# A change to a kernel

A Trainium2 kernel in raw Bass. Each change is traced through the code before it is run; then its result is given, and at the end why.

## The inputs

From the reference program:

~~~python
kernel_name = 'mk_adaln_d1_jaxref_r8_2d99ca'
_drawn_inputs = setup_inputs
def setup_inputs(seed: int=0):
    np.random.seed(seed)
    _w = jnp.asarray
    def _L0_attn_setup():
        import jax, jax.numpy as jnp
        import numpy as np
        B, S, D = (2, 256, 128)
        H = 16
        DK = 128
        DV = 128
        EPS = 1e-05
        key = jax.random.key(seed)
        k1, k2, k3, k4 = jax.random.split(key, 4)
        x = jax.random.normal(k1, (B, S, D), dtype=jnp.float32)
        Wq = jax.random.normal(k2, (DK, D), dtype=jnp.float32) * 0.02
        Wk = jax.random.normal(k3, (DK, D), dtype=jnp.float32) * 0.02
        Wv = jax.random.normal(k4, (DV, D), dtype=jnp.float32) * 0.02
        return {'x': x, 'Wq': Wq, 'Wk': Wk, 'Wv': Wv}
    _L0_attn_in = _L0_attn_setup()
    def _L0_ffn_setup():
        import jax, jax.numpy as jnp
        import numpy as np
        B, S, D, H, E, K = (2, 256, 128, 256, 8, 2)
        key = jax.random.key(seed)
        ks = jax.random.split(key, 8)
        s_in = 1.0 / np.sqrt(D)
        s_hid = 1.0 / np.sqrt(H)
        return {'x': jax.random.normal(ks[0], (B, S, D), dtype=jnp.float32), 'w1': jax.random.normal(ks[1], (E, D, H), dtype=jnp.float32) * s_in, 'b1': jax.random.normal(ks[2], (E, H), dtype=jnp.float32) * 0.01, 'w2': jax.random.normal(ks[3], (E, D, H), dtype=jnp.float32) * s_in, 'b2': jax.random.normal(ks[4], (E, H), dtype=jnp.float32) * 0.01, 'w3': jax.random.normal(ks[5], (E, H, D), dtype=jnp.float32) * s_hid, 'b3': jax.random.normal(ks[6], (E, D), dtype=jnp.float32) * 0.01, 'gate_w': jax.random.normal(ks[7], (D, E), dtype=jnp.float32) * s_in}
    _L0_ffn_in = _L0_ffn_setup()
    _L0_c = _w((lambda *s: np.random.randn(*s).astype(np.float32) * 0.05)(16, 128))
    _L0_wmod = _w((lambda *s: np.random.randn(*s).astype(np.float32) * 0.05)(128, 6 * 128) * 128 ** (-0.5))
    _d = {'L0_attn_x': _L0_attn_in['x'], 'L0_attn_Wq': _L0_attn_in['Wq'], 'L0_attn_Wk': _L0_attn_in['Wk'], 'L0_attn_Wv': _L0_attn_in['Wv'], 'L0_ffn_w1': _L0_ffn_in['w1'], 'L0_ffn_b1': _L0_ffn_in['b1'], 'L0_ffn_w2': _L0_ffn_in['w2'], 'L0_ffn_b2': _L0_ffn_in['b2'], 'L0_ffn_w3': _L0_ffn_in['w3'], 'L0_ffn_b3': _L0_ffn_in['b3'], 'L0_ffn_gate_w': _L0_ffn_in['gate_w'], 'L0_c': _L0_c, 'L0_wmod': _L0_wmod}
    _x0 = _d['L0_attn_x']
    _d['L0_attn_x'] = jax.random.normal(jax.random.fold_in(jax.random.key(seed), 1), (16, 512, 128), dtype=_x0.dtype)
    del _x0
    return _d
def setup_inputs(seed=0):
    import zlib
    import numpy as np
    out = dict(_drawn_inputs(seed))
    spreads = {}
    factors = {'L0_attn_Wq': 8.0,
     'L0_attn_Wk': 8.0,
     'L0_attn_Wv': 8.0,
     'L0_ffn_b1': 50.381,
     'L0_ffn_b2': 53.035,
     'L0_ffn_b3': 30.673}
    for name, (base, spread) in spreads.items():
        noise = np.random.default_rng([zlib.crc32(name.encode()), seed]).standard_normal(out[name].shape)
        drawn = base * np.exp(spread * noise) if base else spread * noise
        out[name] = jnp.asarray(drawn.astype(out[name].dtype))
    for name, factor in factors.items():
        out[name] = (out[name] * factor).astype(out[name].dtype)
    return out
~~~

## The kernel

This version passes the check below. Parts that the changes do not touch are left out, as marked.

~~~python
from contextlib import ExitStack
import numpy as np
import concourse.bass as bass
from concourse import mybir
F32 = mybir.dt.float32
BF16 = mybir.dt.bfloat16
F32R = mybir.dt.float32r
U32 = mybir.dt.uint32
I32 = mybir.dt.int32
ALU = mybir.AluOpType
ACT = mybir.ActivationFunctionType
AX_X = mybir.AxisListType.X
P = 128
NB, S, D = 16, 512, 128
# ... lines 15 to 22 left out
HALF = 64
# ... lines 24 to 29 left out
PAIR = 2 * TOK
MCOLS = 32
BUFS = 3
TT = S // P
E, HID = 8, 256
# ... lines 35 to 43 stand in the diff
WIDE = D + 2
AT_W, AT_TOKEN = D, D + 1
# ... lines 46 to 53 stand in the diff
W3B = AT_B3 + 1
WCOPY = 4
TWO_ONES = 0x3F803F80
DMA = 16
FRONT = ("x_turn", "q", "k", "v")
def misc_uses(b):
    uses = [
        (1, "max_rows", b - 1, 1), (5, "h_turn", b - 3, 0), (7, "logits", b - 3, 0), (12, "pos", b - 3, 0), (8, "mean", b - 2, 0),
        (9, "max_rows", b, 0), (10, "var", b - 2, 0), (15, "z_turn", b - 2, 0),
# ... lines 63 to 88 left out
def build(nc, x, wqT, wkT, wvT, w1, b1T, w2, b2T, w3, b3, gate_w, cT, wmod, out):
    ctx = ExitStack()
    with ctx:
        def sb(name, shape, dt=F32):
            return ctx.enter_context(nc.sbuf_tensor(name, shape, dt))
# ... lines 94 to 112 left out
        before = sb("before", [P, P])
# ... lines 114 to 116 left out
        block_no = sb("block_no", [1, max(BLOCKS)])
# ... lines 118 to 133 left out
        probs = sb("probs", [P, 8, S])
# ... lines 135 to 184 left out
        logits = sb("logits", [P, TT, E])
# ... lines 186 to 196 left out
        in_all = sb("in_all", [P, len(GROUPS), E])
        placed = sb("placed", [P, 2, TT, E])
        pos = sb("pos", [P, TT, E])
        sums = [sb(f"sums{i}", [P, 2, TT, E // 2 >> i]) for i in range(2)]
        f_mean_neg = sb("f_mean_neg", [P, TT])
# ... lines 202 to 210 stand in the diff
        jump = sb("jump", [1, E])
        idle_at = [sb(f"idle_at{g}", [1, E], I32) for g in range(len(GROUPS))]
        passed = sb("passed", [1, max(BLOCKS), E])
        jumped = sb("jumped", [1, max(BLOCKS), E])
        block_e_f = sb("block_e_f", [1, max(BLOCKS)])
        block_at_f = sb("block_at_f", [1, max(BLOCKS)])
        block_e = [sb(f"block_e{g}", [1, max(BLOCKS)], I32) for g in range(len(GROUPS))]
        block_at = [sb(f"block_at{g}", [1, max(BLOCKS)], I32) for g in range(len(GROUPS))]
        w12_parts = sb("w12_parts", [P, E, 2, 2 * HID], F32R)
        Qt, Kt = [], []
        with ExitStack() as attention:
            for i in range(BUFS):
                Qt.append(attention.enter_context(nc.sbuf_tensor(f"Qt{i}", [P, N8, S], BF16)))
                Kt.append(attention.enter_context(nc.sbuf_tensor(f"Kt{i}", [P, N8, S], BF16)))
# ... lines 225 to 229 left out
        row_in = [sb(f"row_in{i}", [P, BT, WIDE]) for i in range(RING)]
        yt = sb("yt", [P, BLK])
        w12_cur = [sb(f"w12_cur{i}", [P, 2, 2 * HID], F32R) for i in range(2)]
        w3b_cur = [sb(f"w3b_cur{i}", [P, W3B]) for i in range(3)]
        ht_first = [sb(f"ht_first{i}", [P, BLK], F32R) for i in range(2)]
# ... lines 235 to 242 stand in the diff
        score_a = bank[0:3]
        score_b = bank[3:6]
# ... lines 245 to 255 stand in the diff
        s_expert_w = sem("s_expert_w")
        s_const = sem("s_const")
        s_first_e = sem("s_first_e")
        s_jump_base = sem("s_jump_base")
# ... lines 260 to 351 left out
        s_row_in = [sem(f"s_row_in{i}") for i in range(RING)]
# ... lines 353 to 364 left out
        s_y_scattered = [sem(f"s_y_scattered{i}") for i in range(Y_RING)]
# ... lines 366 to 373 left out
                stage(b, b % 2)
        def b_is(b, n):
            return isinstance(b, int) and b == n
        def has(b, first, last):
            return not isinstance(b, int) or first <= b <= last
# ... lines 379 to 385 stand in the diff
            return g, n - sum(BLOCKS[:g])
        def scattered(eng, n):
            eng.wait_ge(s_y_scattered[n % Y_RING], (n // Y_RING + 1) * BT * DMA)
        def wait_apart(eng, semaphore, value):
            eng.wait_ge(semaphore, value)
# ... lines 391 to 403 left out
        def _(sp):
# ... lines 405 to 504 left out
            def x_back_load(b):
                if later(b):
                    wait_apart(sp, s_misc_read, misc_index("z_turn", b - 1) + 1)
                sp.dma_start(x_back[:], x[b].rearrange("(t p) c -> p t c", p=P)).then_inc(s_x_back, DMA)
            def x2_store(b):
                wait_apart(sp, s_misc_read, misc_index("z_turn", b) + 1)
                sp.dma_start(x2_dram[b].rearrange("(t p) c -> p t c", p=P), x2_out[:]).then_inc(s_x2_stored, DMA)
            def mod_load(f):
# ... lines 513 to 516 left out
                sp.dma_start(mod_all[:, f % 2].rearrange("p j c -> p (j c)"), mod_dram[f:f + 1]
                             .broadcast_to([P, 3 * D])).then_inc(s_mod_all[f % 2], DMA)
            def idle_fill(k):
                sp.wait_ge(s_idle_row, k + 2)
                first = SPARE + IDLE_STEP * P * k
                sp.dma_start(rows_dram[first:first + IDLE_STEP * P].rearrange("(p j) c -> p (j c)", p=P),
                             rows[:].rearrange("p f k t c -> p (f k t c)")).then_inc(s_idle_filled, DMA)
            def idle_store(g):
                sp.wait_ge(s_table, TABLE * (g + 1))
                for e in range(E):
                    at = sp.value_load(idle_at[g][0:1, e:e + 1], min_val=0, max_val=SPARE)
                    idle = SPARE + e * BLK
                    sp.dma_start(rows_dram[bass.ds(at, BLK)], rows_dram[idle:idle + BLK]).then_inc(s_idle, DMA)
            def group_ready(g):
                for par in range(2):
                    count = sum(1 for f in range(GROUPS[g][1]) if f % 2 == par)
                    sp.wait_ge(s_scattered[par], 2 * TT * count * DMA)
                sp.wait_ge(s_idle, E * (g + 1) * DMA)
            def row_load(n):
# ... lines 536 to 541 left out
                sp.dma_start(row_in[n % RING][:].rearrange("p t c -> p (t c)"),
                             rows_dram[bass.ds(at, BLK)].rearrange("(p t) c -> p (t c)", t=BT))\
                    .then_inc(s_row_in[n % RING], DMA)
# ... lines 545 to 561 left out
            def stage(b, par):
# ... lines 563 to 578 left out
                    k_load(b + 1)
                if b == NB:
                    idle_store(0)
                    sp.wait_ge(s_b, (NB - 1) * STEPS)
                    for n in range(RING):
# ... lines 584 to 591 stand in the diff
                    front_store(b + 2, "k")
                if has(b, 0, NB - 2):
                    v_load(b + 1)
                if has(b, 0, NB - 3):
                    front_store(b + 2, "v")
# ... lines 597 to 600 left out
                if b in (0, 1):
                    idle_fill(b + 1)
# ... lines 603 to 627 left out
            sp.wait_ge(s_mod_rows, 1)
            sp.dma_start(mod_dram, mod_rows[:].rearrange("b j c -> b (j c)")).then_inc(s_mod_stored, DMA)
            over_stages(sp, stage)
            mod_load(NB - 2)
            def piece(n):
# ... lines 633 to 639 stand in the diff
            for n in range(BLOCKS[0]):
                piece(n)
                if n + RING < N_BLOCKS:
                    row_load(n + RING)
            for b in range(NB):
                result_load(b)
                if BLOCKS[0] + b + RING < N_BLOCKS:
                    row_load(BLOCKS[0] + b + RING)
# ... lines 648 to 654 left out
        def _(pool):
# ... lines 656 to 677 left out
            for g in range(len(GROUPS)):
                pool.memset(jump_base[:, g], float(CAPS[g])).then_inc(s_jump_base, 1)
            pool.wait_ge(s_jump_base, len(GROUPS))
            for g in range(len(GROUPS)):
                spare = SPARE + IDLE // 2 * BLK
                pool.memset(jump_base[:, g, E - 1:E], float(spare - BASES[g] - (E - 1) * CAPS[g])).then_inc(s_jump_base, 1)
            pool.affine_select(out=first_e[:], in_=first_e[:], compare_op=ALU.is_ge, fill=0.0, base=0,
                               pattern=[[1, E], [-1, E]], channel_multiplier=0).then_inc(s_first_e, 1)
            def expert_bias():
                pool.wait_ge(s_bias_in, 3 * DMA)
                pool.wait_ge(s_expert_w, (2 + HC) * DMA)
# ... lines 689 to 710 left out
            def x_power(first, last):
                at = slice(TT * first, TT * last)
                pool.wait_ge(s_x_ve, x_group(first) + 1)
                pool.tensor_tensor(x_rstd[:, at], x_ve[:, at], neg_half[:, at], ALU.pow).then_inc(s_x_rstd, 1)
            def f_sums(f):
                pool.wait_ge(s_f_mv, TT * (f + 1))
                pool.tensor_scalar(f_ve[:], f_mv[:, :, 1], EPS, None, ALU.add).then_inc(s_f_ve, 1)
            def f_move(f):
                pool.tensor_scalar(f_mean_neg[:], f_mv[:, :, 0], -1.0, None, ALU.mult).then_inc(s_f_neg, 1)
# ... lines 720 to 723 left out
                pool.tensor_tensor(f_shift[:], f_mean_neg[:], f_rstd[:], ALU.mult).then_inc(s_f_shift, 1)
            def y_move(b):
# ... lines 726 to 728 left out
                pool.tensor_tensor(y_scale[:], mod[:, 2, b:b + 1], y_rstd[:], ALU.mult).then_inc(s_y_scale, 1)
                pool.tensor_scalar(y_mean_neg[:], y_mean[:], -1.0, None, ALU.mult).then_inc(s_y_neg, 1)
                pool.wait_ge(s_y_scale, b + 1)
                pool.wait_ge(s_y_neg, b + 1)
                pool.tensor_tensor(y_shift[:], y_mean_neg[:], y_scale[:], ALU.mult).then_inc(s_y_shift, 1)
# ... lines 734 to 738 left out
            def gap_one(f):
# ... lines 740 to 742 left out
                pool.tensor_scalar(gap_sum[:], gap_exp[:], 1.0, None, ALU.add).then_inc(s_score, 1)
            def second_score(f):
                pool.wait_ge(s_score, 3 * f + 2)
                pool.tensor_tensor(score[:, 1], gap_exp[:], score[:, 0], ALU.mult).then_inc(s_score, 1)
            def places(f):
                pool.wait_ge(s_misc_read, misc_index("pos", f) + 1)
# ... lines 749 to 753 left out
                pool.tensor_tensor(sums[0][:], placed[:, :, :, 0:4], placed[:, :, :, 4:8], ALU.add).then_inc(s_sums, 1)
                pool.wait_ge(s_sums, 2 * f + 1)
                pool.tensor_tensor(sums[1][:], sums[0][:, :, :, 0:2], sums[0][:, :, :, 2:4], ALU.add).then_inc(s_sums, 1)
# ... lines 757 to 759 left out
            def y_power(b):
                pool.wait_ge(s_misc_read, misc_index("var", b) + 1)
                pool.tensor_tensor(y_rstd[:], y_ve[:], neg_half[:, 0:1], ALU.pow).then_inc(s_y_rstd, 1)
            def y_normal(b):
# ... lines 764 to 766 left out
                pool.tensor_tensor(y_scale[:], mod[:, 2, b:b + 1], y_rstd[:], ALU.mult).then_inc(s_y_scale, 1)
                pool.wait_ge(s_y_scale, b + 1)
                if b:
                    pool.wait_ge(s_misc_full, misc_index("z_turn", b - 1) + 1)
                pool.tensor_scalar(z[:], y[:], y_mean[:], y_scale[:], ALU.subtract, ALU.mult).then_inc(s_z, 1)
            def add_h(b):
                pool.wait_ge(s_back, (b + 1) * 6 * DMA)
                for a in range(2):
                    half = slice(S // 2 * a, S // 2 * (a + 1))
                    pool.tensor_tensor(attn[:, half].rearrange("p (j i s) -> p j i s", j=4, i=2),
                                       num[:, 2 * a:2 * a + 2].rearrange("p i (j s) -> p j i s", s=TOK),
                                       den_inv[:, half].rearrange("p (j i s) -> p j i s", j=4, i=2), ALU.mult)\
                        .then_inc(s_attn, 1)
                pool.wait_ge(s_attn, 2 * (b + 1))
                if later(b):
                    pool.wait_ge(s_z, b)
                pool.tensor_tensor(y[:], attn[:], h_back[:], ALU.add).then_inc(s_y, 1)
            def front_power(f):
                pool.wait_ge(s_f_ve, f + 1)
                pool.tensor_tensor(f_rstd[:], f_ve[:], neg_half[:, 0:TT], ALU.pow).then_inc(s_f_rstd, 1)
            def front_rows(f):
# ... lines 788 to 790 left out
                pool.tensor_tensor(f_scaled[:], f_norm[:], mod_all[:, par, 1].unsqueeze(1).broadcast_to([P, TT, D]),
                                   ALU.mult).then_inc(s_f_scaled, 1)
# ... lines 793 to 795 left out
                else:
                    pool.wait_ge(s_idle_filled, IDLE * BLK // (IDLE_STEP * P) * DMA)
# ... lines 798 to 802 left out
            def tokens(f):
                if f >= NB - 2:
                    pool.wait_ge(s_scattered[f % 2], 2 * TT * (f // 2) * DMA)
                for k in range(2):
                    pool.iota(rows[:, f % 2, k, :, AT_TOKEN].bitcast(I32), [[2 * P, TT]], base=2 * S * f + k,
                              channel_multiplier=2).then_inc(s_token, 1)
            def idle_rows(k):
                pool.wait_ge(s_idle_row, 1)
                if k:
                    pool.wait_ge(s_idle_filled, k * DMA)
                pool.iota(rows[:].rearrange("p f k t c -> p (f k t) c")[:, :, AT_TOKEN].bitcast(I32), [[1, IDLE_STEP]],
                          base=IDLE_TOKEN + IDLE_STEP * P * k, channel_multiplier=IDLE_STEP).then_inc(s_idle_row, 1)
            def front_hits(f):
# ... lines 816 to 818 left out
                if f:
                    pool.wait_ge(s_misc_full, misc_index("pos", f - 1) + 1)
                pool.tensor_tensor(hits[:], pick[:, 0], pick[:, 1], ALU.add).then_inc(s_hits, 1)
# ... lines 822 to 826 left out
                for t in range(1, TT + 1):
                    pool.wait_ge(s_ahead, (TT + 1) * f + t)
                    to = ahead[:, par, t] if t < TT else in_all[:, group_of(f)]
                    pool.tensor_tensor(to, ahead[:, par, t - 1], hits[:, t - 1], ALU.add).then_inc(s_ahead, 1)
                pool.wait_ge(s_ahead, (TT + 1) * (f + 1))
            def front_slots(f):
                par = f % 2
                pool.wait_ge(s_slot_f, f + 1)
                if f:
                    pool.wait_ge(s_scattered[1 - par], 2 * TT * ((f + 1) // 2) * DMA)
                pool.tensor_copy(slot[:], slot_f[:]).then_inc(s_slot, 1)
                pool.wait_ge(s_score, 3 * (f + 1))
                pool.tensor_copy(rows[:, par, :, :, AT_W], score[:]).then_inc(s_w_col, 1)
                pool.wait_ge(s_slot, f + 1)
                pool.wait_ge(s_w_col, f + 1)
                pool.wait_ge(s_h_row, 2 * (f + 1))
                pool.wait_ge(s_token, 2 * (f + 1))
            def scatter(f, k):
                for t in range(TT):
                    pool.indirect_dma_start(rows_dram, bass.IndirectOffsetOnAxis(ap=slot[:, k, t:t + 1], axis=0),
                                            rows[:, f % 2, k, t], None).then_inc(s_scattered[f % 2], DMA)
            def stage(b, par):
# ... lines 849 to 852 left out
                if has(b, 3, NB):
                    f_sums(b - 3)
                    front_power(b - 3)
                    f_move(b - 3)
                if has(b, 4, NB):
                    scatter(b - 4, 1)
                if has(b, 3, NB):
                    front_rows(b - 3)
                if has(b, 1, NB - 3):
                    split_q(b + 2)
                if has(b, 2, NB + 1):
# ... lines 864 to 871 stand in the diff
                    idle_rows(2)
                if b == 2:
                    expert_bias()
                if b == 0:
                    split_q(2)
                    split_k(2)
                    idle_rows(1)
                if has(b, 3, NB):
                    gap(b - 3)
                    front_hits(b - 3)
# ... lines 882 to 910 left out
            def scatter_y(n):
                pool.wait_ge(s_y_row, n + 1)
                for t in range(BT):
                    pool.indirect_dma_start(y2_dram,
                                            bass.IndirectOffsetOnAxis(
                                                ap=row_in[n % RING][:, t, AT_TOKEN:AT_TOKEN + 1].bitcast(U32), axis=0),
# ... lines 917 to 926 stand in the diff
            for n in range(N_BLOCKS):
                piece(n)
                scatter_y(n)
        @block.vector
        def _(dve):
# ... lines 932 to 936 left out
            def modulation():
# ... lines 938 to 946 left out
                dve.tensor_tensor(gates, mod_sign[:], mod_abs[:], ALU.mult).then_inc(s_mod, 1)
                dve.wait_ge(s_mod_turn, 1)
                dve.tensor_copy(mod_rows[:].rearrange("b j c -> b (j c)"), bank[1][0:NB, 0:3 * D]).then_inc(s_mod_rows, 1)
# ... lines 950 to 967 left out
            def front_variance(first, last):
                at = slice(TT * first, TT * last)
                dve.wait_ge(s_x_mv, TT * last)
                dve.tensor_scalar(x_ve[:, at], x_mv[:, at, 1], EPS, None, ALU.add).then_inc(s_x_ve, 1)
            def front_shift(first, last):
                at = slice(TT * first, TT * last)
                dve.wait_ge(s_x_rstd, x_group(first) + 1)
                dve.scalar_tensor_tensor(x_shift[:, at], x_mv[:, at, 0], -1.0, x_rstd[:, at], ALU.mult, ALU.mult)\
                    .then_inc(s_x_shift, 1)
            def maximum(b, r, h):
# ... lines 978 to 985 left out
                dve.tensor_reduce(neg_max[:, side, a, col:col + 1], score_a[m % 3][:],
                                  AX_X, ALU.max, negate=True).then_inc(s_max, 1)
# ... lines 988 to 992 left out
            def add_h(b):
                dve.wait_ge(s_back, (b + 1) * 6 * DMA)
                for a in range(2):
                    half = slice(S // 2 * a, S // 2 * (a + 1))
                    dve.tensor_tensor(attn[:, half].rearrange("p (j i s) -> p j i s", j=4, i=2),
                                       num[:, 2 * a:2 * a + 2].rearrange("p i (j s) -> p j i s", s=TOK),
                                       den_inv[:, half].rearrange("p (j i s) -> p j i s", j=4, i=2), ALU.mult)\
                        .then_inc(s_attn, 1)
                dve.wait_ge(s_attn, 2 * (b + 1))
                if later(b):
                    dve.wait_ge(s_z, b)
                dve.tensor_tensor(y[:], attn[:], h_back[:], ALU.add).then_inc(s_y, 1)
            def front_hits(f):
# ... lines 1006 to 1008 left out
                if f:
                    dve.wait_ge(s_misc_full, misc_index("pos", f - 1) + 1)
                dve.tensor_tensor(hits[:], pick[:, 0], pick[:, 1], ALU.add).then_inc(s_hits, 1)
# ... lines 1012 to 1016 left out
                for t in range(1, TT + 1):
                    dve.wait_ge(s_ahead, (TT + 1) * f + t)
                    to = ahead[:, par, t] if t < TT else in_all[:, group_of(f)]
                    dve.tensor_tensor(to, ahead[:, par, t - 1], hits[:, t - 1], ALU.add).then_inc(s_ahead, 1)
                dve.wait_ge(s_ahead, (TT + 1) * (f + 1))
            def end_stats(b):
                dve.wait_ge(s_y, b + 1)
                dve.bn_stats(y_stats[:], y[:]).then_inc(s_y_stats, 1)
                wait_apart(dve, s_y_stats, b + 1)
                dve.bn_aggr(y_mv[:], y_stats[:]).then_inc(s_y_mv, 1)
            def end_mean(b):
                dve.wait_ge(s_misc_full, misc_index("mean", b) + 1)
                if b:
                    dve.wait_ge(s_z, b)
                dve.tensor_copy(y_mean[:], misc[:, 0:1]).then_inc(s_misc_read, 1)
                dve.wait_ge(s_misc_read, misc_index("mean", b) + 1)
                dve.tensor_tensor(y_dev[:], y_mv[:, 0:1], y_mean[:], ALU.subtract).then_inc(s_y_dev, 1)
            def end_square(b):
                dve.wait_ge(s_y_dev, b + 1)
                dve.tensor_tensor(y_dev2[:], y_dev[:], y_dev[:], ALU.mult).then_inc(s_y_dev2, 1)
                dve.wait_ge(s_y_dev2, b + 1)
                dve.tensor_tensor(y_sq[:], y_dev2[:], y_mv[:, 1:2], ALU.add).then_inc(s_y_sq, 1)
            def end_var(b):
                dve.wait_ge(s_misc_full, misc_index("var", b) + 1)
                dve.tensor_scalar(y_ve[:], misc[:, 0:1], EPS, None, ALU.add).then_inc(s_misc_read, 1)
            def end_shift(b):
                dve.wait_ge(s_y_rstd, b + 1)
                if later(b):
                    dve.wait_ge(s_z, b)
                dve.tensor_tensor(y_scale[:], mod[:, 2, bass.ds(b, 1)], y_rstd[:], ALU.mult).then_inc(s_y_scale, 1)
                dve.wait_ge(s_y_scale, b + 1)
                dve.scalar_tensor_tensor(y_shift[:], y_mean[:], -1.0, y_scale[:], ALU.mult, ALU.mult)\
                    .then_inc(s_y_shift, 1)
            def end_x2(b):
                dve.wait_ge(s_misc_full, misc_index("z_turn", b) + 1)
                if later(b):
                    dve.wait_ge(s_x2_stored, b * DMA)
                    dve.wait_ge(s_f_norm, TT * b)
                dve.wait_ge(s_x_back, (b + 1) * DMA)
                dve.tensor_tensor(x2_out[:].rearrange("p t c -> p (t c)"), misc[:],
                                  x_back[:].rearrange("p t c -> p (t c)"), ALU.add).then_inc(s_misc_read, 1)
            def front_x2(f, tiles):
                dve.wait_ge(s_misc_read, misc_index("z_turn", f) + 1)
                for t in tiles:
                    dve.bn_stats(f_stats[:, t], x2_out[:, t]).then_inc(s_f_stats, 1)
            def front_sums(f):
                if f:
                    dve.wait_ge(s_f_norm, TT * f)
                aggregate(f_stats, f_mv, f, s_f_stats, s_f_mv)
                if f >= NB - 2:
                    dve.wait_ge(s_f_mv, TT * (f + 1))
                    dve.tensor_scalar(f_ve[:], f_mv[:, :, 1], EPS, None, ALU.add).then_inc(s_f_ve, 1)
            def front_rows(f):
                par = f % 2
                dve.wait_ge(s_f_norm, TT * (f + 1))
                dve.wait_ge(s_mod_all[par], (f // 2 + 1) * DMA)
                dve.tensor_tensor(f_scaled[:], f_norm[:], mod_all[:, par, 1].unsqueeze(1).broadcast_to([P, TT, D]),
                                  ALU.mult).then_inc(s_f_scaled, 1)
                dve.wait_ge(s_f_scaled, f + 1)
                dve.wait_ge(s_scattered[par], 2 * TT * (f // 2) * DMA)
                dve.tensor_tensor(rows[:, par, 0, :, 0:D], f_scaled[:],
                                  mod_all[:, par, 0].unsqueeze(1).broadcast_to([P, TT, D]), ALU.add).then_inc(s_h_row, 1)
            def front_shift2(f):
                dve.wait_ge(s_f_rstd, f + 1)
                dve.scalar_tensor_tensor(f_shift[:], f_mv[:, :, 0], -1.0, f_rstd[:], ALU.mult, ALU.mult).then_inc(s_f_shift, 1)
            def front_top(f):
                dve.wait_ge(s_misc_full, misc_index("logits", f) + 1)
                dve.tensor_copy(logits[:].rearrange("p t e -> p (t e)"), misc[:, 0:TT * E]).then_inc(s_misc_read, 1)
                dve.wait_ge(s_misc_read, misc_index("logits", f) + 1)
                if f:
                    dve.wait_ge(s_gap, f)
                for t in range(TT):
                    dve.max(top[:, t], logits[:, t]).then_inc(s_top, 1)
# ... lines 1090 to 1097 left out
            def front_best(f, k):
                if k == 0:
                    dve.wait_ge(s_tied, f + 1)
                    dve.tensor_tensor(coded[:], tied[:], code8[:].unsqueeze(1).unsqueeze(1).broadcast_to([P, 2, TT, E]),
                                      ALU.mult).then_inc(s_coded, 1)
                dve.wait_ge(s_coded, 2 * f + 1 + k)
                dve.tensor_reduce(best[:, k], coded[:, k], AX_X, ALU.max).then_inc(s_best, 1)
            def front_pick(f, k):
# ... lines 1106 to 1108 left out
                dve.tensor_tensor(pick[:, k], best[:, k].unsqueeze(2).broadcast_to([P, TT, E]),
                                  code8[:].unsqueeze(1).broadcast_to([P, TT, E]), ALU.is_equal).then_inc(s_pick, 1)
# ... lines 1111 to 1114 left out
            def front_choice(f):
                front_top(f)
                front_tied(f)
                for k in range(2):
                    front_best(f, k)
                    front_pick(f, k)
            def front_pos(f):
                dve.wait_ge(s_misc_full, misc_index("pos", f) + 1)
                if f:
                    dve.wait_ge(s_placed, f)
                dve.tensor_copy(pos[:].rearrange("p t e -> p (t e)"), misc[:, 0:TT * E]).then_inc(s_misc_read, 1)
# ... lines 1126 to 1130 left out
            def front_score(f):
                dve.wait_ge(s_gap_exp, f + 1)
                dve.tensor_scalar(gap_sum[:], gap_exp[:], 1.0, None, ALU.add).then_inc(s_score, 1)
                dve.wait_ge(s_score, 3 * f + 1)
                if f:
                    dve.wait_ge(s_w_col, f)
                dve.reciprocal(score[:, 0], gap_sum[:]).then_inc(s_score, 1)
                dve.wait_ge(s_score, 3 * f + 2)
                dve.tensor_tensor(score[:, 1], gap_exp[:], score[:, 0], ALU.mult).then_inc(s_score, 1)
            def front_place(f):
                dve.wait_ge(s_misc_full, misc_index("pos", f) + 1)
                dve.tensor_tensor(placed[:], pick[:], misc[:, 0:TT * E].rearrange("p (t e) -> p t e", e=E)
                                  .unsqueeze(1).broadcast_to([P, 2, TT, E]), ALU.mult).then_inc(s_misc_read, 1)
                dve.wait_ge(s_misc_read, misc_index("pos", f) + 1)
                if f:
                    dve.wait_ge(s_slot, f)
                dve.tensor_reduce(slot_f[:], placed[:], AX_X, ALU.add).then_inc(s_slot_f, 1)
            def table(g):
                step = [TABLE * g]
                def put(ins):
                    step[0] += 1
                    ins.then_inc(s_table, 1)
                    dve.wait_ge(s_table, step[0])
                nb = BLOCKS[g]
                dve.wait_ge(s_misc_full, misc_index("count", g) + 1)
                dve.wait_ge(s_first_e, 1)
                dve.wait_ge(s_jump_base, 2 * len(GROUPS))
# ... lines 1158 to 1166 stand in the diff
                put(dve.tensor_tensor(passed[:, 0:nb], block_no[:, 0:nb].unsqueeze(2).broadcast_to([1, nb, E]),
                                      upto[:].unsqueeze(1).broadcast_to([1, nb, E]), ALU.is_ge))
                put(dve.tensor_reduce(block_e_f[:, 0:nb], passed[:, 0:nb], AX_X, ALU.add))
                put(dve.tensor_scalar(block_e_f[:, 0:nb], block_e_f[:, 0:nb], float(E - 1), None, ALU.min))
                put(dve.tensor_copy(block_e[g][:, 0:nb], block_e_f[:, 0:nb]))
                put(dve.tensor_tensor(jumped[:, 0:nb], passed[:, 0:nb], jump[:].unsqueeze(1).broadcast_to([1, nb, E]),
                                      ALU.mult))
                put(dve.tensor_reduce(block_at_f[:, 0:nb], jumped[:, 0:nb], AX_X, ALU.add))
                put(dve.scalar_tensor_tensor(block_at_f[:, 0:nb], block_no[:, 0:nb], float(BLK), block_at_f[:, 0:nb],
                                             ALU.mult, ALU.add))
                put(dve.tensor_scalar(block_at[g][:, 0:nb], block_at_f[:, 0:nb], float(BASES[g]), None, ALU.add))
# ... lines 1178 to 1229 left out
            dve.memset(pv_bank[:], 0.0).then_inc(s_clear, 1)
# ... lines 1231 to 1248 left out
                front_sum(b - 1)
            front_sum(NB - 1)
            front_variance(3, NB)
            over_stages(dve, stage)
# ... lines 1253 to 1266 stand in the diff
                b = n - BLOCKS[0] - 4
                if 0 <= b < GROUPS[0][1]:
                    finish(b)
            def rest(n):
                dve.wait_ge(s_ht_first, n + 1)
                if n >= 2:
                    dve.wait_ge(s_up, HC * (n - 1))
                dve.tensor_tensor(ht_rest[n % 2][:], ht_bank[:], ht_first[n % 2][:].bitcast(F32), ALU.subtract)\
                    .then_inc(s_ht_rest, 1)
            def gate(n, c):
                u = HC * n + c
# ... lines 1278 to 1280 left out
                dve.scalar_tensor_tensor(hidden[n % 2][:, c], up_value[c][:], w3b_cur[n % 3][:, AT_B2 + c:AT_B2 + c + 1],
                                         gate_act[c], ALU.add, ALU.mult).then_inc(s_hid, 1)
# ... lines 1283 to 1289 left out
            def finish(b):
# ... lines 1291 to 1293 left out
                dve.tensor_tensor(y_sum, y2_in[:, b % 2, :, 0], y2_in[:, b % 2, :, 1], ALU.add).then_inc(s_y_sum, 1)
# ... lines 1295 to 1302 left out
                dve.tensor_tensor(y_out[:, b % 2], y_gated, x2_in[:, b % 2], ALU.add).then_inc(s_fin, 1)
            rest(0)
            rest(1)
            for c in range(HC):
                gate(0, c)
            for n in range(N_BLOCKS):
                if n + 2 < N_BLOCKS:
                    rest(n + 2)
                if n + 1 < N_BLOCKS:
                    gate(n + 1, 0)
                if n:
                    weigh(n - 1)
                if n + 1 < N_BLOCKS:
                    gate(n + 1, 1)
                piece(n)
            weigh(N_BLOCKS - 1)
            for b in range(N_BLOCKS - BLOCKS[0] - 4, NB):
                finish(b)
        @block.scalar
        def _(act):
            act.wait_ge(s_c, DMA)
            act.activation(c_silu[:], c_sb[:], ACT.Silu).then_inc(s_c_silu, 1)
            def evacuate(what, b, g=0):
                act.wait_ge(s_misc_full, misc_index(what, b, g) + 1)
# ... lines 1327 to 1347 left out
                if what == "h_turn":
                    if later(b):
                        act.wait_ge(s_misc_full, misc_index("logits", b - 1) + 1)
# ... lines 1351 to 1361 left out
            def end_z(b):
                act.wait_ge(s_y_shift, b + 1 if b < NB - 1 else NB - 1)
                if later(b):
                    act.wait_ge(s_misc_full, misc_index("z_turn", b - 1) + 1)
                act.activation(z[:], y[:], ACT.Identity, bias=y_shift[:], scale=y_scale[:]).then_inc(s_z, 1)
# ... lines 1367 to 1373 left out
            def exps(b, j, halfway):
                if j >= 2 or later(b):
                    act.wait_ge(s_pv, b * QUADS + j - 1)
                for k in range(4):
                    n = b * STEPS + 4 * j + k
                    act.wait_ge(s_b, n + 1)
                    act.activation(probs[:, 4 * (j % 2) + (k ^ 1)], score_b[n % 3][:], ACT.Exp).then_inc(s_exp, 1)
                    if k == 1:
                        halfway()
            def copy_o(b, g):
# ... lines 1384 to 1386 left out
                act.activation(o_sb[:, g % 2], pv_bank[:], ACT.Copy).then_inc(s_o, 1)
# ... lines 1388 to 1390 left out
            def front_gap(f):
                act.wait_ge(s_gap, f + 1)
                if f:
                    act.wait_ge(s_score, 3 * f)
                act.activation(gap_exp[:], top_gap[:], ACT.Exp, scale=-1.0).then_inc(s_gap_exp, 1)
            def expert_first(i):
                act.wait_ge(s_expert_w, (2 + HC) * DMA)
                at = slice(E // WCOPY * i, E // WCOPY * (i + 1))
                act.activation(w12_parts[:, at, 0], w12_parts[:, at, 1].bitcast(F32), ACT.Copy).then_inc(s_w_first, 1)
            def front_norm2(f, tiles):
                act.wait_ge(s_f_shift, f + 1)
                if f:
                    act.wait_ge(s_f_scaled, f)
                for t in tiles:
                    act.activation(f_norm[:, t], x2_out[:, t], ACT.Identity, bias=f_shift[:, t:t + 1],
                                   scale=f_rstd[:, t:t + 1]).then_inc(s_f_norm, 1)
# ... lines 1407 to 1442 left out
            for what in FRONT:
                evacuate(what, 0)
            front_norm(1, range(TT))
            for what in FRONT:
                evacuate(what, 1)
            front_norm(2, range(TT))
# ... lines 1449 to 1457 stand in the diff
            def row_copy(f):
                act.wait_ge(s_h_row, 2 * f + 1)
                act.activation(rows[:, f % 2, 1, :, 0:D], rows[:, f % 2, 0, :, 0:D], ACT.Copy).then_inc(s_h_row, 1)
            def first(n):
                act.wait_ge(s_ht, n + 1)
                if n >= 2:
                    act.wait_ge(s_up, HC * (n - 1))
                act.activation(ht_first[n % 2][:], ht_bank[:], ACT.Copy).then_inc(s_ht_first, 1)
            def weights(n):
                g, i = block_at_n(n)
                if i == 0:
                    act.wait_ge(s_table, TABLE * (g + 1))
                e = act.value_load(block_e[g][0:1, i:i + 1], min_val=0, max_val=E - 1)
                if n >= 2:
                    act.wait_ge(s_up, HC * (n - 1))
# ... lines 1473 to 1487 left out
            def out_bias(n):
# ... lines 1489 to 1491 left out
                act.activation(yt[:], yt_bank[:], ACT.Identity, bias=w3b_cur[n % 3][:, AT_B3:AT_B3 + 1]).then_inc(s_yt, 1)
# ... lines 1493 to 1513 left out
        def _(pe):
# ... lines 1515 to 1519 left out
            def fill(what, b, g=0):
# ... lines 1521 to 1561 left out
                if what == "count":
                    pe.wait_ge(s_ahead, (TT + 1) * GROUPS[b][1])
                    ins = pe.matmul(misc[:, 0:E], ones[:], in_all[:, b], start=True, stop=True)
                ins.then_inc(s_misc_full, 1)
            def pass_a(b, r, h):
                g, c = r // 4, r % 4
                a, n = head(g, h)
                first = HALF * a
# ... lines 1570 to 1575 left out
                pe.matmul(score_a[m % 3][:], Qt[b % BUFS][first:first + ROWS, n, P * c:P * c + P],
                          Kt[b % BUFS][first:first + ROWS, n], start=True, stop=True).then_inc(s_a, 1)
            def pass_b(b, j, k):
                g, c = j // 4, j % 4
                a, n = head(g, k ^ 1)
                first = HALF * a
# ... lines 1582 to 1586 left out
                pe.matmul(score_b[m % 3][:], Kt[b % BUFS][first:first + ROWS + PARTS, n, P * c:P * c + P],
                          Qt[b % BUFS][first:first + ROWS + PARTS, n], start=True, stop=True).then_inc(s_b, 1)
# ... lines 1589 to 1619 left out
            fill("x_turn", 0)
            pe.wait_ge(s_mod, 1)
            pe.wait_ge(s_w, 4 * DMA)
            for j in range(3):
                ins = pe.transpose(bank[1][0:NB, D * j:D * j + D], mod[:, 3 + j], ident[:])
            ins.then_inc(s_mod_turn, 1)
            for f in range(2):
                for what in FRONT:
                    if (what, f) != ("x_turn", 0):
                        fill(what, f)
            pe.wait_ge(s_mod_rows, 1)
# ... lines 1631 to 1640 stand in the diff
            def turn(n):
                pe.wait_ge(s_row_in[n % RING], (n // RING + 1) * DMA)
                if n:
                    pe.wait_ge(s_ht_rest, n)
                for t in range(BT):
                    ins = pe.transpose(ht_bank[:, P * t:P * t + P], row_in[n % RING][:, t, 0:D], ident[:])
                ins.then_inc(s_ht, 1)
            def up(n, c):
                u = HC * n + c
# ... lines 1650 to 1661 left out
            def down(n):
                pe.wait_ge(s_hid, HC * (n + 1))
# ... lines 1664 to 1713 left out
~~~

## The check

Each version is built for the chip and then run in the instruction-level simulator with its race detector on. The run must end, and the outputs must be finite and agree with the reference within bounds. A version can fail by a data race, a semaphore race, a deadlock, NaN or inf, wrong values, a read of memory that it has not written, or a refusal by the build. The simulator fills memory that was never written with NaN and refuses most reads of bytes that still belong to an earlier tile.

## Change 1, to the kernel above

~~~diff
--- before.py
+++ after.py
@@ -35,9 +35,10 @@
 HC = HID // P
 EPS = 1e-5
 GROUPS = ((0, 12), (12, 16))
-BLK = 512
+BLK = 384
 BT = BLK // P
 BLOCKS = [((last - first) * S * 2 + E * (BLK - 1)) // BLK for first, last in GROUPS]
+MOST = max(((last - first) * S + BLK - 1) // BLK for first, last in GROUPS)
 CAPS = [(last - first) * S + BLK for first, last in GROUPS]
 BASES = [sum(E * cap for cap in CAPS[:g]) for g in range(len(GROUPS))]
 SPARE = sum(E * cap for cap in CAPS)
@@ -46,8 +47,8 @@
 IDLE_TOKEN = 2 * NB * S
 IDLE = 16
 IDLE_STEP = 2 * 2 * TT
-RING = 7
-Y_RING = 4
+RING = 9
+Y_RING = 5
 AT_B1 = HC * D
 AT_B2 = AT_B1 + HC
 AT_B3 = AT_B2 + HC
@@ -202,9 +203,8 @@
         y_mean_neg = sb("y_mean_neg", [P, 1])
         slot_f = sb("slot_f", [P, 2, TT])
         slot = sb("slot", [P, 2, TT], U32)
-        n_i = sb("n_i", [1, E], I32)
         n_f = sb("n_f", [1, E])
-        blocks_i = sb("blocks_i", [1, E], I32)
+        begun = sb("begun", [1, E, MOST])
         blocks_f = sb("blocks_f", [1, E])
         upto_all = sb("upto_all", [1, E, E])
         upto = sb("upto", [1, E])
@@ -235,8 +235,8 @@
         ht_rest = [sb(f"ht_rest{i}", [P, BLK], F32R) for i in range(2)]
         y_rows = [sb(f"y_rows{i}", [P, BT, D]) for i in range(Y_RING)]
         gb_in = sb("gb_in", [P, 2, D])
-        hidden = [probs[:, HC * i:HC * i + HC] for i in range(2)]
-        gate_act = [probs[:, 4 + i] for i in range(2)]
+        hidden = [probs[:, HC * i:HC * i + HC, 0:BLK] for i in range(2)]
+        gate_act = [probs[:, 4 + i, 0:BLK] for i in range(2)]
         y_sum = probs[:, 6].rearrange("p (t c) -> p t c", t=TT)
         y_gated = probs[:, 7].rearrange("p (t c) -> p t c", t=TT)
         bank = [ctx.enter_context(nc.psum_tensor(f"bank{i}", [P, S], F32)) for i in range(8)]
@@ -245,11 +245,11 @@
         pv_bank = bank[6]
         misc = bank[7]
         misc_bf = misc[:].bitcast(BF16)
-        up_gate = (bank[0], bank[2])
-        up_value = (bank[1], bank[3])
-        yt_bank = bank[4]
-        y_bank = pv_bank
-        ht_bank = bank[5]
+        up_gate = (bank[0][:, 0:BLK], bank[2][:, 0:BLK])
+        up_value = (bank[1][:, 0:BLK], bank[3][:, 0:BLK])
+        yt_bank = bank[4][:, 0:BLK]
+        y_bank = pv_bank[:, 0:BLK]
+        ht_bank = bank[5][:, 0:BLK]
         s_c = sem("s_c")
         s_wmod = sem("s_wmod")
         s_w = sem("s_w")
@@ -379,7 +379,7 @@
         def later(b, n=1):
             return not isinstance(b, int) or b >= n
         N_CONST = 16
-        TABLE = 15
+        TABLE = 14
         N_BLOCKS = sum(BLOCKS)
         def block_at_n(n):
             g = 0 if n < BLOCKS[0] else 1
@@ -584,8 +584,6 @@
                         row_load(n)
                 if b == 0:
                     idle_fill(0)
-                if b == 2:
-                    idle_fill(3)
                 if has(b, 0, NB - 3):
                     front_store(b + 2, "x_turn")
                     front_store(b + 2, "q")
@@ -633,7 +631,7 @@
                 steps = {
                     0: lambda: (inv_store(NB - 1, 1), inv_load(NB - 1, 1)),
                     2: lambda: (x2_store(NB - 2), x_back_load(NB - 1), mod_load(NB - 1)),
-                    14: lambda: x2_store(NB - 1), 24: lambda: idle_store(1),
+                    17: lambda: x2_store(NB - 1), 30: lambda: idle_store(1),
                 }
                 if n in steps:
                     steps[n]()
@@ -864,8 +862,6 @@
                     add_h(b - 2)
                 if has(b, 1, NB - 3):
                     split_k(b + 2)
-                if b == 2:
-                    idle_rows(3)
                 if has(b, 0, NB - 1):
                     split_max(b, 0)
                 if b == 1:
@@ -917,10 +913,10 @@
                                             y_rows[n % Y_RING][:, t], None).then_inc(s_y_scattered[n % Y_RING], DMA)
             def piece(n):
                 steps = {
-                    0: lambda: scatter(NB - 3, 1), 2: lambda: front_power(NB - 2), 3: lambda: tokens(NB - 2),
-                    6: lambda: tokens(NB - 1), 9: lambda: y_power(NB - 1), 15: lambda: front_power(NB - 1),
-                    16: lambda: (front_slots(NB - 2), scatter(NB - 2, 0)), 17: lambda: scatter(NB - 2, 1),
-                    24: lambda: (front_slots(NB - 1), scatter(NB - 1, 0)), 25: lambda: scatter(NB - 1, 1),
+                    0: lambda: scatter(NB - 3, 1), 2: lambda: front_power(NB - 2), 4: lambda: tokens(NB - 2),
+                    7: lambda: tokens(NB - 1), 11: lambda: y_power(NB - 1), 19: lambda: front_power(NB - 1),
+                    20: lambda: (front_slots(NB - 2), scatter(NB - 2, 0)), 21: lambda: scatter(NB - 2, 1),
+                    30: lambda: (front_slots(NB - 1), scatter(NB - 1, 0)), 31: lambda: scatter(NB - 1, 1),
                 }
                 if n in steps:
                     steps[n]()
@@ -1158,9 +1154,10 @@
                 put(dve.tensor_copy(idle_at[g][:], misc[0:1, 0:E]))
                 dve.tensor_tensor(n_f[:], misc[0:1, 0:E], region[0:1, g], ALU.subtract).then_inc(s_misc_read, 1)
                 dve.wait_ge(s_misc_read, misc_index("count", g) + 1)
-                put(dve.tensor_scalar(n_i[:], n_f[:], float(BLK - 1), None, ALU.add))
-                put(dve.tensor_scalar(blocks_i[:], n_i[:], 9, None, ALU.logical_shift_right))
-                put(dve.tensor_copy(blocks_f[:], blocks_i[:]))
+                put(dve.scalar_tensor_tensor(begun[:], block_no[:, 0:MOST].unsqueeze(1).broadcast_to([1, E, MOST]),
+                                             float(BLK), n_f[:].unsqueeze(2).broadcast_to([1, E, MOST]),
+                                             ALU.mult, ALU.is_lt))
+                put(dve.tensor_reduce(blocks_f[:], begun[:], AX_X, ALU.add))
                 put(dve.tensor_tensor(upto_all[:], first_e[:], blocks_f[:].unsqueeze(1).broadcast_to([1, E, E]), ALU.mult))
                 put(dve.tensor_reduce(upto[:], upto_all[:], AX_X, ALU.add))
                 put(dve.scalar_tensor_tensor(jump[:], blocks_f[:], -float(BLK), jump_base[:, g], ALU.mult, ALU.add))
@@ -1253,14 +1250,14 @@
             def piece(n):
                 steps = {
                     1: lambda: end_inv(NB - 1), 2: lambda: (end_x2(NB - 2), front_x2(NB - 2, range(TT)), front_sums(NB - 2)),
-                    5: lambda: (front_shift2(NB - 2), add_h(NB - 1), end_stats(NB - 1)),
-                    7: lambda: (front_rows(NB - 2), end_mean(NB - 1), end_square(NB - 1)), 9: lambda: end_var(NB - 1),
-                    10: lambda: (front_choice(NB - 2), front_hits(NB - 2)),
-                    12: lambda: (front_score(NB - 2), front_place(NB - 2), end_shift(NB - 1)),
-                    15: lambda: (end_x2(NB - 1), front_x2(NB - 1, range(TT)), front_sums(NB - 1)), 18: lambda: front_shift2(NB - 1),
-                    20: lambda: front_rows(NB - 1),
-                    22: lambda: (front_choice(NB - 1), front_hits(NB - 1)),
-                    24: lambda: (front_score(NB - 1), front_place(NB - 1)), 25: lambda: table(1),
+                    6: lambda: (front_shift2(NB - 2), add_h(NB - 1), end_stats(NB - 1)),
+                    9: lambda: (front_rows(NB - 2), end_mean(NB - 1), end_square(NB - 1)), 11: lambda: end_var(NB - 1),
+                    12: lambda: (front_choice(NB - 2), front_hits(NB - 2)),
+                    15: lambda: (front_score(NB - 2), front_place(NB - 2), end_shift(NB - 1)),
+                    19: lambda: (end_x2(NB - 1), front_x2(NB - 1, range(TT)), front_sums(NB - 1)), 22: lambda: front_shift2(NB - 1),
+                    25: lambda: front_rows(NB - 1),
+                    27: lambda: (front_choice(NB - 1), front_hits(NB - 1)),
+                    30: lambda: (front_score(NB - 1), front_place(NB - 1)), 31: lambda: table(1),
                 }
                 if n in steps:
                     steps[n]()
@@ -1449,9 +1446,9 @@
             over_stages(act, stage)
             def piece(n):
                 steps = {
-                    6: lambda: front_norm2(NB - 2, range(TT)), 7: lambda: row_copy(NB - 2), 8: lambda: evacuate("h_turn", NB - 2),
-                    11: lambda: front_gap(NB - 2), 13: lambda: end_z(NB - 1), 19: lambda: front_norm2(NB - 1, range(TT)),
-                    20: lambda: row_copy(NB - 1), 21: lambda: evacuate("h_turn", NB - 1), 23: lambda: front_gap(NB - 1),
+                    7: lambda: front_norm2(NB - 2, range(TT)), 9: lambda: row_copy(NB - 2), 10: lambda: evacuate("h_turn", NB - 2),
+                    14: lambda: front_gap(NB - 2), 16: lambda: end_z(NB - 1), 24: lambda: front_norm2(NB - 1, range(TT)),
+                    25: lambda: row_copy(NB - 1), 26: lambda: evacuate("h_turn", NB - 1), 29: lambda: front_gap(NB - 1),
                 }
                 if n in steps:
                     steps[n]()
@@ -1631,10 +1628,10 @@
             over_stages(pe, stage)
             def piece(n):
                 steps = {
-                    1: lambda: fill("z_turn", NB - 2), 6: lambda: fill("mean", NB - 1), 8: lambda: (fill("h_turn", NB - 2), fill("var", NB - 1)),
-                    9: lambda: fill("logits", NB - 2), 11: lambda: fill("pos", NB - 2), 14: lambda: fill("z_turn", NB - 1),
-                    21: lambda: fill("h_turn", NB - 1), 22: lambda: fill("logits", NB - 1), 23: lambda: fill("pos", NB - 1),
-                    25: lambda: fill("count", 1),
+                    1: lambda: fill("z_turn", NB - 2), 7: lambda: fill("mean", NB - 1), 10: lambda: (fill("h_turn", NB - 2), fill("var", NB - 1)),
+                    11: lambda: fill("logits", NB - 2), 14: lambda: fill("pos", NB - 2), 17: lambda: fill("z_turn", NB - 1),
+                    26: lambda: fill("h_turn", NB - 1), 27: lambda: fill("logits", NB - 1), 29: lambda: fill("pos", NB - 1),
+                    31: lambda: fill("count", 1),
                 }
                 if n in steps:
                     steps[n]()
~~~

### Trace

1. Hunks in order.
 - Constants: `BLK` 512→384, so `BT` 4→3; new `MOST`; `BLOCKS`, `CAPS`, `BASES` and `SPARE` follow.
 - `RING` 7→9, `Y_RING` 4→5: numbers of `row_in`, `y_rows` and their semaphores.
 - `n_i`, `blocks_i` removed; `begun` [1,8,MOST] added.
 - `hidden`, `gate_act`: first `BLK` columns of `probs`.
 - `up_gate`, `up_value`, `yt_bank`, `y_bank`, `ht_bank`: banks 0 to 6 cut to `BLK` columns.
 - `TABLE` 15→14.
 - SP: `idle_fill(3)` removed; piece steps 14→17, 24→30.
 - Pool: `idle_rows(3)` removed; piece steps moved.
 - DVE `table`: shift replaced by compare and reduce.
 - DVE, Act, PE piece steps moved.

2. Block counts. `BLOCKS[0]` = (12·512·2 + 8·383)//384 = 15352//384 = 39. `BLOCKS[1]` = (4096 + 3064)//384 = 7160//384 = 18. `N_BLOCKS` is 57. Formerly they were 16376//512 = 31, 8184//512 = 15, and 46. `MOST` = 6527//384 = 16, below the 39 columns of `block_no`.

3. Space. `row_in` goes from 7·4·130·4 = 14560 to 9·3·130·4 = 14040 bytes per partition; `y_rows` from 8192 to 7680; `yt`, `ht_first` and `ht_rest` shrink by 512, 1024 and 1024. `begun` adds 512, `passed` and `jumped` 256 each, the small block rows a few tens each. The total falls. A 384-column fp32 output is 1536 bytes, inside a 2 KiB PSUM bank.

4. Ring aliasing. `row_in` and its followers are declared after the `attention` stack closes, so they may reuse Qt/Kt bytes. SP's `sp.wait_ge(s_b, (NB - 1) * STEPS)` precedes the first row loads. Batch 15 uses slot 0, which could still be read; what sits over it is decided in lines 225 to 229, left out. Sizes only shrink here, so `row_in` starts where it did.

5. Table arithmetic. `begun` holds (j·384 < n) for j = 0..15; n = 0 gives no ones, n = 385 gives two, n = 6144 gives sixteen. The reduction therefore gives ceil(n/384). Both inputs are fp32 SBUF at partition 0 with broadcast free dims, and the output [1,8,16] matches. Each `put` waits for its own increment, so reading `begun` in the next instruction is ordered. `n_f` is ordered by the `s_misc_read` wait. Is `TABLE` right? Puts: `idle_at`, `begun`, `blocks_f`, `upto_all`, `upto`, `jump` make six, and the following eight make 14. It matches.

6. Idle rows. The idle area holds 16·384 = 6144 rows; one fill writes `IDLE_STEP * P` = 2048. Three fills cover it, and `IDLE * BLK // (IDLE_STEP * P)` = 3 is the count Pool waits for. Fills 0, 1, 2 remain, each with its `idle_rows`. A fourth would have passed the end, so the removal agrees. Idle blocks per group are at most 39−32 = 7 and 18−11 = 7, below the eight spare ones at `IDLE // 2 * BLK`.

7. Moved steps. For batch 14: PE `logits` at 11, DVE choice at 12, PE `pos` at 14, Act gap at 14, DVE score and place at 15, Pool slots at 20. For batch 15: DVE `end_shift` 15, Act `end_z` 16, PE `z_turn` 17, DVE `end_x2` 19, Act `front_norm2` 24, DVE rows 25, PE `pos` 29, DVE score 30, table 31. The order of the `misc` fills is the old one. SP reaches `idle_store(1)` at piece 30, having requested rows up to 29+9 = 38; `table(1)` at DVE piece 31 needs `rest(33)`, whose row is already requested. Row 39, the first of group 1, is loaded after that store. No cycle appears in the printed lines.

8. Row loads on SP: the first loop reaches row 38+9 = 47; the second gives 48+b for b = 0..8, ending at 56. All 57 rows are loaded.

9. The other loops built on block counts: DVE `piece` has `b = n - BLOCKS[0] - 4` with `if 0 <= b < GROUPS[0][1]: finish(b)`. Do these and the tail cover all 16 batches? Old numbers: n up to 45 gives b = 0..10, and the tail `range(N_BLOCKS - BLOCKS[0] - 4, NB)` is 11..15; together 0..15. New numbers: b = n − 43. At n = 43, b = 0; at n = 54, b = 11; at n = 55, b = 12, which fails `b < 12`; at n = 56, b = 13, which also fails. The tail starts at 57−39−4 = 14. So `finish(12)` and `finish(13)` are never emitted. Neither printed line changes in the diff.

10. Consequence. `finish` is the printed place where DVE increments `s_fin` and `s_y_sum`, once per batch in the lines shown; they now reach 14, not 16. SP still runs `for b in range(NB): result_load(b)`, and `y2_in[:, b % 2]`, `x2_in[:, b % 2]`, `y_out[:, b % 2]` are two-slot buffers. Reusing slot 0 for batch 14 requires batch 12 to be finished: a cumulative wait of about 13 finishes, with only 12 made. `finish(14)` in turn needs batch 14's load. Each would wait for the other. An output store of the last batch, expecting 16 finishes, could not be met either. The exact waits in `result_load`, in lines 1291 to 1302 and in the store code are left out; were they somehow absent, batches 12 and 13 of the output would be wrong.

11. Remaining places. `scattered` uses `n // Y_RING + 1` with `BT * DMA`, and `scatter_y` makes `BT` transfers per block, so the counts agree. `hidden` and `gate_act` remain inside their former `probs` slices.

12. Weighing. Blocks, table, idle rows and steps close. The missing `finish(12)` and `finish(13)` are certain on every schedule, since they follow from static Python ranges. The likeliest first symptom is a hang on finish counts that never arrive, met near the end of the run; wrong or unwritten output would follow only if the unseen waits did not count finishes. The forecast is a deadlock.

Verdict before the run: it deadlocks (chance of passing: 3 in 100).

### Result

The version deadlocked.

~~~text
DeadlockException: Deadlock detected!
simulate(): machine quiescent with 5 timeline(s) still parked — deadlock:
  Core 0: SP waits for DVE, DVE waits for SP.
  Core 0: SP is stuck at I-2291 (DMACopy, kernel.py:549): s_fin (Sem246) is 12 and must be >= 13. DVE I-9244 (TensorTensor, kernel.py:1300) would add 1, but comes 5 instructions after I-9237, where DVE is stuck; 1 more instruction would add to it.
  Core 0: DVE is stuck at I-9237 (EventSemaphore, just before kernel.py:1291): s_y2_in0 (Sem242) is 336 and must be >= 384. SP I-2291 (DMACopy, kernel.py:549) would add 16, but SP is stuck at it; 2 more instructions would add to it.
  Core 0: ACT is stuck at I-22932 (EventSemaphore, just after kernel.py:1489): barrier_Pool_Activation_PE_DVE_SP_release (Sem97) is 0 and must be >= 1. PL I-22941 (EventSemaphore) would add 4, but comes 1 instruction after I-22940, where PL is stuck.
  Core 0: PE is stuck at I-22934 (EventSemaphore, just after kernel.py:1673): barrier_Pool_Activation_PE_DVE_SP_release (Sem97) is 0 and must be >= 1. PL I-22941 (EventSemaphore) would add 4, but comes 1 instruction after I-22940, where PL is stuck.
  Core 0: PL is stuck at I-22940 (EventSemaphore, just after kernel.py:910): barrier_Pool_Activation_PE_DVE_SP_gather (Sem96) is 2 and must be >= 4. SP I-22937 (Drain, just after kernel.py:561) would add 1, but comes 12 instructions after I-2291, where SP is stuck; 1 more instruction would add to it.
~~~

## Trying a fix

Steps 9 and 10 found it: the skipped `finish(12)` and `finish(13)` leave `s_fin` at 12, where SP's batch 14 load needs 13. DVE, already in `finish(14)`, sees `s_y2_in0` at 336 = 7·48, not 384. The tail must start at batch 12.

~~~diff
--- before.py
+++ after.py
@@ -1314,5 +1314,5 @@
                 piece(n)
             weigh(N_BLOCKS - 1)
-            for b in range(N_BLOCKS - BLOCKS[0] - 4, NB):
+            for b in range(min(GROUPS[0][1], N_BLOCKS - BLOCKS[0] - 4), NB):
                 finish(b)
         @block.scalar
~~~

The loop finishes 0 to 11 and the tail now 12 to 15, so all 16 come once and in order. `finish(12)` gives SP its thirteenth count. The tail follows the last `weigh`, so group 1's blocks need nothing from it. No space or semaphore is added. The hang came after DVE's last block, but the final stores and the output values are still unchecked; a fault there is the remaining, small risk. Chance of passing: 91 in 100.

The patched version passed the check.

The run confirms the cure: the patched version, not run on a chip, passes, so the final stores and output values that the forecast left open agree with the reference too. No wait was added and no hunk of the change is given up. The two restored finishes, of batches 12 and 13, belong to group 1 and follow the last `weigh`. The moved steps, the new table and the rings were tested only together.

## Why change 1 failed

A guarded loop and the tail after it must together cover each batch once. Here the loop ends at the smaller of two bounds, `GROUPS[0][1]` and the batch that the last block reaches, while the tail starts from the block counts alone. Before the change 46 − 31 − 4 = 11 did not exceed 12, so the two met. The rule comes from the code's static ranges. A chip would hang too: the Trainium skill's page on debugging hangs names unsatisfiable semaphore waits as a cause (not run).

The trace in hindsight. Step 9 decided it by recounting both ranges, and step 10 named the cycle; the message bears out its "cumulative wait of about 13 finishes, with only 12 made". A sentence of step 4 is false, without bearing on the verdict: "Sizes only shrink here, so `row_in` starts where it did". Tensors declared before `row_in` grew, as step 3 had counted (`begun` is new, `passed` and `jumped` gain 256 bytes each), so the printed lines do not keep its start.

Step 10 rested on the left-out waits of `result_load` and `finish`, which the message supplied. Step 4 left the `row_in` aliasing to left-out lines. The patched version differs from the failing one in the start of the tail alone, so the simulator accepted that aliasing, the new table arithmetic and the moved steps; nothing more is settled for a chip.

To carry over. When a change moves a count from which loop bounds are built, recompute every range that is shared between a guarded main loop and a tail, and check that together they cover each index exactly once.
